# A change to a kernel

A Trainium2 kernel in raw Bass. Each change is traced through the code before it is run; then its result is given, and at the end why.

## The inputs

From the reference program:

~~~python
kernel_name = 'mk_metaformer_d2_conv_nchw256_r4_e4d76e'
~~~

The reference program's inputs, by name, type and shape:

~~~text
x: float32 [8, 64, 24, 24]
L0_conv_w11: float32 [32, 64]
L0_conv_g1: float32 [32]
L0_conv_b1: float32 [32]
L0_conv_m1: float32 [32]
L0_conv_v1: float32 [32]
L0_conv_w12: float32 [64, 496]
L0_conv_g2: float32 [64]
L0_conv_b2: float32 [64]
L0_conv_m2: float32 [64]
L0_conv_v2: float32 [64]
L0_conv_wfc: float32 [64, 128]
L0_conv_bfc: float32 [64]
L0_ffn_Wr: float32 [64, 8]
L0_ffn_br: float32 [8]
L0_ffn_W1: float32 [8, 64, 128]
L0_ffn_b1: float32 [8, 128]
L0_ffn_W2: float32 [8, 128, 64]
L0_ffn_b2: float32 [8, 64]
L0_ffn_gamma: float32 [64]
L0_ffn_beta: float32 [64]
L1_conv_w: float32 [64, 64, 3, 3]
L1_ffn_Wg: float32 [64, 8]
L1_ffn_bg: float32 [8]
L1_ffn_W1: float32 [8, 64, 256]
L1_ffn_b1: float32 [8, 256]
L1_ffn_W2: float32 [8, 256, 64]
L1_ffn_b2: float32 [8, 64]
~~~

## The kernel

This version passes the check below. Parts that the changes do not touch are left out, as marked.

~~~python
from contextlib import ExitStack
import numpy as np
import concourse.bass as bass
from concourse import mybir
BATCH, CH, HT, WD = 8, 64, 24, 24
PIX = HT * WD
MID = 32
EXP = 8
F0 = 128
F1 = 256
HID = F1 // 128
PAIRS = BATCH // 2
COLS = PAIRS * PIX
BANK = 384
# ... lines 15 to 26 stand in the diff
STAT = BANK // STATS
HALFPIX = PIX // 2
ROWS = HT // 2
GT = 4
TAPS = 9
# ... lines 32 to 34 left out
UNITS = EXP * HID
TEAM = 2
TEAMS = EXP // TEAM
BLOCKS = F1 // 64
F32 = mybir.dt.float32
# ... lines 40 to 44 left out
EARLY = {
    "center": 128, "piece_mean": STATS * 32, "bn1": 4, "bn2": 4, "bfc": 1, "stat_low": 1, "stat_rows": STATS * 128, "w11": 128,
    "l1_sum": 4 * 32, "w12": GT * CH, "half_rows": 4 * 128, "wfcy": 128, "wfcx": 128, "ident": 128,
    "turned": GT * 128,
}
MIX0 = {
    "wr": EXP, "br": EXP, "iota": EXP, "eye8": 8, "diag": 16, "half": BATCH,
# ... lines 52 to 58 stand in the diff
    out, at = {}, 0
    for name, n in table.items():
        out[name] = (at, at + n)
        at += n
# ... lines 63 to 70 stand in the diff
    return -(-(SPANS[q][0] + SPANS[q][1]) // BANK)
def images_for(c):
    return -(-(c + 1) * BANK // PIX)
def images_in(c):
    return c * BANK // PIX
def pieces(c):
    out, a = [], c * BANK
    while a < (c + 1) * BANK:
        p, y0 = a // PIX, a % PIX // WD
        ny = min(HT - y0, ((c + 1) * BANK - a) // WD)
        out.append((p, y0, ny))
# ... lines 82 to 89 stand in the diff
RING = 2
HELD = 4
BOTH_FROM = 7
GATE_LOADS = [[(0, 2), (2, 4), (4, 8)]] + [[(0, 8)]] * (len(SPANS) - 1)
LN_BANK = [[6, 7, 5, 0, 1, 6], [7, 6, 7, 6, 7, 5]]
BATCHES = [[[0], [1, 2], [3, 4, 5]], [[0, 1, 2], [3, 4], [5]]] + [[[0, 1, 2], [3, 4, 5]]] * 3
ROWS_AT = [0, 3, 6, 6, 6]
SUMS_BANK = [[6, 7, 0], [7, 6, 5]]
AMP_BANK = [2, 3]
Y_BANK = [4, 0]
FC_BANK = [5, 1]
SLOTS = 8
# ... lines 102 to 109 stand in the diff
def rooted_by(i, b):
    return len([k for k in range(b + 1) if (i, k) in ROOTED])
def sums_bank(i, b):
    return SUMS_BANK[i][b] if i < 2 else ln_bank(i, BATCHES[i][b][1])
def same_bank(i, c):
    return max([k for k in range(c) if ln_bank(i, k) == ln_bank(i, c)], default=None)
def ln_bank(i, c):
    if (i, c) == (3, 2):
        return GROUP_BANK[1]
    return LN_BANK[i][c] if i < 2 else GROUP_BANK[c // GCH] + (c % GCH + i) % 2
def second_mixture():
    at = [(q, g, b) for q in range(len(SPANS)) for g in range(TEAMS) for b in range(BLOCKS)]
    out = [("hidden", *at[n]) for n in range(2)]
    for n in range(0, STEPS, 2):
        out += [("hidden", *at[k]) for k in range(n + 2, min(n + 4, STEPS))] + [("down", *at[k]) for k in (n, n + 1)]
    return out
ORDER = {
    "PE": """
        unread 9, center 0 0, center 0 1, root 0 0, center 0 2, center 0 3, spread 0 0, root 0 1, amplify 0, center 0 4, center 0 5, spread 0 1, spread 0 2,
        l1 0, root 0 2, amplify 1, turned 0, spread 0 3, spread 0 4, spread 0 5, turned 1, turned 2, l1 1, products 0 0, products 0 1, amplify 2, turned 3,
        l1 2, products 0 2, products 0 3, spread_l1 0, spread_l1 1, products 1 0, amplify 3, products 1 1, products 1 2, products 1 3, products 2 0, l1 3,
        products 2 1, amplify 4, products 2 2, fc 0, fc 1, spread_l1 2, spread_l1 3, l1 4, products 2 3, products 3 0, amplify 5, products 3 1, products 3 2,
        products 3 3, center 1 0, center 1 1, fc 2, products 4 0, l1 5, products 4 1, products 4 2, center 1 2, products 4 3, fc 3, products 5 0, products 5 1,
        root 1 0, products 5 2, products 5 3, spread_l1 4, spread 1 0, spread_l1 5, spread 1 1, spread 1 2, fc 4, fc 5, center 1 3, center 1 4, center 1 5,
        root 1 1, root 1 2, warm 2, spread 1 3, spread 1 4, unread 3, spread 1 5, warm 2, route_logits, warm 2, route_loads, warm 2, route_picks, warm 4,
# ... lines 135 to 143 stand in the diff
        l1 0, l1 1, products 0 3, amplify 3, products 1 3, fc 0, fc 1, amplify 4, l1 2, l1 3, products 2 3, amplify 5, products 3 3, fc 2, fc 3, moments 1 0,
        moments 1 1, moments 1 2, l1 4, l1 5, root 1 0, products 4 3, products 5 3, fc 4, fc 5, moments 1 3, moments 1 4, moments 1 5, root 1 1, root 1 2,
        router, select 0, hidden0 0, select_scaled 0, hidden0 1, hidden0 2, hidden0 3, select 1, hidden0 4, hidden0 5, select_scaled 1, hidden0 6, hidden0 7,
        hidden0 8, hidden0 9, moments 2 0, moments 2 1, moments 2 2, hidden0 10, hidden0 11, hidden0 12, hidden0 13, hidden0 14, hidden0 15, table 0,
        moments 3 0, square 3 1, square 3 2, copy 3 1, copy 3 2, moments 2 3, root 3 0, moments 2 4, moments 2 5, root 2 1, moments 4 0, square 3 3,
        moments 4 1, square 4 2, copy 4 2, copy 3 3, root 4 0, moments 3 4, moments 3 5, root 3 1, table 1, mix 3, gate 0 2, mix 7, moments 4 3, moments 4 4,
        moments 4 5, mix 10, gate 1 2, mix 60,
    """,
    "DVE": """
        constants, root 0 0, spread 0 0, root 0 1, spread 0 1, spread 0 2, l1 0, root 0 2, shifted 0, shifted 1, shifted 2, shifted 3, spread 0 3, spread 0 4,
        l1 1, shifted 4, shifted 5, spread 0 5, shifted 6, shifted 7, l1_split 0, shifted 8, shifted 9, l1_split 1, spread_l1 0, l1 2, shifted 10, shifted 11, shifted 12, shifted 13,
# ... lines 155 to 157 left out
        shifted 45, shifted 46, l1_split 5, shifted 47, root 1 0, fc 3, spread_l1 4, spread 1 0, spread_l1 5, spread 1 1, spread 1 2, fc 4, fc 5, center_w2, root 1 1, root 1 2,
        spread 1 3, spread 1 4, spread 1 5, router, down0 0 1, down0 1 1, root 2 0, spread 2 0, spread 2 1, spread 2 2, down0 2 1, down0 3 1, root 3 0, spread 3 0, spread 3 1, spread 3 2, root 2 1, conv 0, spread 2 3,
        spread 2 4, conv 1, spread 2 5, root 4 0, spread 4 0, spread 4 1, spread 4 2, root 3 1, gate 0 0, gate 0 1, gate 0 2, gate 0 3, turn_all 0,
        spread 3 3, spread 3 4, spread 3 5, conv 2, mix 1, conv 3, mix 1, root 4 1, mix 1, spread 4 3, spread 4 4, spread 4 5, mix 1, gate 1 0, gate 1 1,
        gate 1 2, gate 1 3, mix 1, turn_all 1, mix 15,
    """,
}
def order(engine):
    mix = iter([step for step in second_mixture()
                if engine == "PE" or (engine == "ACT" and step[0] == "hidden")
                or (engine == "DVE" and step[0] == "down" and step[3] == BLOCKS - 1)])
    out = []
    for entry in ORDER[engine].split(","):
        name, *at = entry.split() or [""]
        at = [int(a) for a in at]
# ... lines 173 to 177 left out
def build(nc, x, early_in, mix0_in, late_in, gates_hbm, out):
# ... lines 179 to 182 left out
    with ctx:
        def sb(name, shape, dt=F32):
            return ctx.enter_context(nc.sbuf_tensor(name, shape, dt))
        def sem(name):
            return ctx.enter_context(nc.semaphore(name))
# ... lines 188 to 190 left out
        def E(name, rows=128):
            return early[0:rows, at_e[name][0]:at_e[name][1]]
        def M(name, rows=128):
            return mix0[0:rows, at_m[name][0]:at_m[name][1]]
        def L(name, rows=128):
            return late[0:rows, at_l[name][0]:at_l[name][1]]
        X = sb("X", [128, COLS])
        D = sb("D", [128, COLS])
        Q = sb("Q", [128, COLS])
        N = sb("N", [128, COLS])
# ... lines 201 to 219 left out
        gram = h1[:, :, 0:BANK]
        yraw = sb("yraw", [128, COLS])
# ... lines 222 to 237 left out
        w2sel = sb("w2sel", [128, BATCH, 2, CH])
        w2b1sel = sb("w2b1sel", [128, 4 * PAIRS, CH + 1])
        img = sb("img", [128, PAIRS, PADN])
        gB_odd = sb("gB_odd", [128, EXP * 512])
        lg, key, gcmp, gw, pick1 = (yraw[:, q * GN * EXP:(q + 1) * GN * EXP].rearrange("p (n e) -> p n e", e=EXP)
# ... lines 243 to 250 stand in the diff
        PS = ctx.enter_context(nc.psum_tensor("PS", [128, 8, 512], F32))
        def pair(k, n=BANK, lo=0, hi=128):
            return PS[lo:hi, 2 * k:2 * k + 2, 0:n]
        def psum(bank):
            return PS[:, bank, 0:BANK]
# ... lines 256 to 261 left out
        x_in = [sem(f"x_in{i}") for i in range(PAIRS)]
        first_ld, rows_ld, early_ld, mix0_ld, late_ld = sem("first_ld"), sem("rows_ld"), sem("early_ld"), sem("mix0_ld"), sem("late_ld")
        filled, still, second_x = sem("filled"), sem("still"), sem("second_x")
        bn_a, bn_b = sem("bn_a"), sem("bn_b")
        fold = sem("fold")
        epsset = sem("epsset")
        root = sem("root")
        rows_zero, sel_zero, sel_done = sem("rows_zero"), sem("sel_zero"), sem("sel_done")
        LN = [{k: sem(f"ln{i}_{k}") for k in
               ("centered", "squared", "copied", "summed", "rooted", "inverted", "spread", "normed")}
              for i in range(5)]
        amp_mm, amp_done = sem("amp_mm"), sem("amp_done")
        moved_in = [sem(f"moved_in{i}") for i in range(SLOTS)]
        moved_sw = [sem(f"moved_sw{i}") for i in range(SLOTS)]
        l1_mm, l1_max, l1_inv, l1_sq, l1_bc = sem("l1_mm"), sem("l1_max"), sem("l1_inv"), sem("l1_sq"), sem("l1_bc")
        l1_high, l1_rows, half_done = sem("l1_high"), sem("l1_rows"), sem("half_done")
        turned_mm, gram_done, y_mm, y_copied = sem("turned_mm"), sem("gram_done"), sem("y_mm"), sem("y_copied")
        y_scaled, y_act, fc_mm, x1_done = sem("y_scaled"), sem("y_act"), sem("fc_mm"), sem("x1_done")
        rt, rt_pe, rt_act = sem("rt"), sem("rt_pe"), sem("rt_act")
        w2_less = sem("w2_less")
        sel_w1, sel_w1p, sel_w2, sel_b1 = sem("sel_w1"), sem("sel_w1p"), sem("sel_w2"), sem("sel_b1")
        sel_w2p, sel_b1p = sem("sel_w2p"), sem("sel_b1p")
        f0_mm, f0_act, f0_out, f0_res = sem("f0_mm"), sem("f0_act"), sem("f0_out"), sem("f0_res")
        x2_done = sem("x2_done")
# ... lines 286 to 292 stand in the diff
        f1_out, o_mul, o_add = sem("f1_out"), sem("o_mul"), sem("o_add")
        stored = sem("stored")
        def down_bank(m):
            return 6 if m >= BOTH_FROM and m % 2 else 4
        def ring(n):
# ... lines 298 to 317 left out
        def _(sp):
            sp.dma_start(X[0:64, 0:PIX], xv[0, 0]).then_inc(x_in[0], 16)
            sp.dma_start(early[:, 0:at_e["stat_rows"][0]], early_in[:, 0:at_e["stat_rows"][0]]).then_inc(first_ld, 16)
            sp.dma_start(early[:, at_e["stat_rows"][0]:at_e["l1_sum"][0]], early_in[:, at_e["stat_rows"][0]:at_e["l1_sum"][0]]).then_inc(rows_ld, 16)
            for p in range(2, PAIRS):
                sp.dma_start(X[0:64, p * PIX:(p + 1) * PIX], xv[p, 0]).then_inc(x_in[p], 16)
            sp.dma_start(early[:, at_e["l1_sum"][0]:], early_in[:, at_e["l1_sum"][0]:]).then_inc(early_ld, 16)
            sp.dma_start(mix0[:, :], mix0_in).then_inc(mix0_ld, 16)
            for c in range(NCH):
                for t in range(GT if c else 0):
                    shift_group(sp, moved_in, c, t, (0, 1))
# ... lines 329 to 339 stand in the diff
                    for half in range(2):
                        src = gates_hbm[EXP * half + e0:EXP * half + e1, a:a + n].unsqueeze(0).to_broadcast([64, e1 - e0, n])
                        sp.dma_start(gB[q % 2][64 * half:64 * half + 64, e0:e1, 0:n], src).then_inc(gB_in[q][k], 16)
            def store(q):
                a, n = SPANS[q]
                sp.wait_ge(o_add, EXP * (q + 1))
                count = 0
                for p in range(a // PIX, -(-(a + n) // PIX)):
                    lo, hi = max(a, p * PIX), min(a + n, (p + 1) * PIX)
                    for half in range(2):
                        if half == 0 or q < len(SPANS) - 1:
                            sp.dma_start(ov[half][:, p, lo - p * PIX:hi - p * PIX], X[64 * half:64 * half + 64, lo:hi]).then_inc(stored, 16)
# ... lines 352 to 354 left out
            sp.wait_ge(f0_mm, 4 * PAIRS)
# ... lines 356 to 359 left out
            for q in range(len(SPANS)):
                if q + 2 < len(SPANS):
                    sp.wait_ge(o_mul, EXP * (q + 1))
                    gates_over_channels(q + 2)
                sent += store(q)
            sp.wait_ge(stored, 16 * sent)
        @block.tensor
        def _(pe):
            spare = [(4, filled, 1)]
            def center(i, c):
                if i == 0:
# ... lines 371 to 375 left out
                    if same_bank(0, c) is not None:
                        pe.wait_ge(LN[0]["normed"], same_bank(0, c) + 1)
                elif i == 1:
                    pe.wait_ge(x1_done, c + 1)
                    k = same_bank(1, c)
                    if k is None:
                        pe.wait_ge(LN[0]["normed"], max(k for k in range(NCH) if ln_bank(0, k) == ln_bank(1, c)) + 1)
                    elif batch_of(1, k) == batch_of(1, c):
                        pe.wait_ge(LN[1]["squared"], k + 1)
                        pe.wait_ge(LN[1]["copied"], k + 1)
                    else:
                        pe.wait_ge(LN[1]["normed"], k + 1)
                else:
# ... lines 389 to 395 left out
                    if k < 2 and i > 2:
                        pe.wait_ge(LN[i - 1]["normed"], GCH * g + k + 2)
                    if (i, c) == (3, 2):
                        pe.wait_ge(f0_act, 4 * PAIRS)
                    elif k == 2:
                        pe.wait_ge(LN[i]["squared"], c - 1)
                        pe.wait_ge(LN[i]["copied"], c - 1)
                pe.matmul(psum(ln_bank(i, c)), E("center"), X[:, chunk(c)], start=True, stop=True).then_inc(LN[i]["centered"], 1)
# ... lines 404 to 409 left out
            def warm(n, conv_read=0):
                pe.wait_ge(filled, 1)
                pe.wait_ge(first_ld, 16)
                pe.wait_ge(amp_done, 2 * NCH)
                if conv_read:
                    pe.wait_ge(x3_done, 1)
                for _ in range(n):
                    pe.matmul(PS[:, AMP_BANK[1], 0:256], fill[:, :], early[:, 0:256], start=True, stop=True, skip_group_check=True)
            def root_(i, b):
# ... lines 419 to 423 left out
                for c in cs:
                    if i != 2 and ln_bank(i, c) == bank:
                        pe.wait_ge(LN[i]["copied"], c + 1)
                mean = E("piece_mean").rearrange("p (k m) -> p k m", k=STATS)
                for k in range(STATS):
                    for j, c in enumerate(cs):
                        a = c * BANK + k * STAT
                        mm = pe.matmul(PS[32 * j:32 * j + 32, bank, BANK:BANK + STAT], mean[:, k], Q[:, a:a + STAT],
                                       start=k == 0, stop=k == STATS - 1, skip_group_check=True)
                mm.then_inc(LN[i]["summed"], 1)
            def spread(i, c):
                b = batch_of(i, c)
                cs = BATCHES[i][b]
                if (i, c) == (0, 0):
                    pe.wait_ge(rows_zero, 1)
                    pe.wait_ge(sel_done, GCH)
                pe.wait_ge(LN[i]["inverted"], b + 1)
                if i != 2:
# ... lines 442 to 449 stand in the diff
                for k in range(STATS):
                    mm = pe.matmul(PS[:, ln_bank(i, c), k * STAT:(k + 1) * STAT], stat_sel[:, cs.index(c), k],
                                   rows[:, ROWS_AT[i] + b, :], start=True, stop=True, skip_group_check=True)
                mm.then_inc(LN[i]["spread"], 1)
            def amplify(c):
                pe.wait_ge(rows_ld, 16)
                pe.wait_ge(LN[0]["normed"], c + 1)
# ... lines 457 to 459 left out
                for half in range(2):
                    q = slice(64 * half, 64 * half + 64)
                    pe.matmul(psum(AMP_BANK[half]), E("w11")[q], N[q, chunk(c)], start=True, stop=True).then_inc(amp_mm, 1)
            def l1(c):
                pe.wait_ge(early_ld, 16)
                pe.wait_ge(amp_done, 2 * c + 2)
                w = E("l1_sum").rearrange("p (k m) -> p k m", k=PIECES)
                for half in range(2):
                    for k in range(PIECES):
                        mm = pe.matmul(PS[32 * k:32 * k + 32, AMP_BANK[0], BANK:BANK + PIECE], w[:, half], amp[:, c, half, k * PIECE:(k + 1) * PIECE],
                                       start=half == 0, stop=half == 1, skip_group_check=True)
                mm.then_inc(l1_mm, 1)
                if c == NCH - 1:
                    spare.append((AMP_BANK[0], l1_max, NCH))
            def turned(t):
                pe.wait_ge(early_ld, 16)
                pe.wait_ge(amp_done, 2)
                pe.wait_ge(LN[0]["normed"], 3)
# ... lines 478 to 482 left out
            def products(c, t):
                pe.wait_ge(gram_done, 8 * c + 2 * t + 2)
                if t == 0 and c == 1:
                    pe.wait_ge(LN[0]["normed"], 4)
# ... lines 487 to 489 left out
                for half in range(2):
                    mm = pe.matmul(PS[64 * half:64 * half + 64, Y_BANK[c % 2], 0:BANK], w, gram[:, 2 * (t % 2) + half, :],
                                   start=t == 0, stop=t == GT - 1, skip_group_check=True)
                mm.then_inc(y_mm, 1)
                if t == GT - 1 and Y_BANK[c % 2] == spare[-1][0]:
                    spare.append((4, y_copied, c + 1))
            def spread_l1(c):
# ... lines 497 to 500 left out
                if c < 2:
                    pe.wait_ge(LN[0]["normed"], (3, 5)[c])
                else:
                    pe.wait_ge(x1_done, c - 1)
                for k in range(PIECES):
                    mm = pe.matmul(PS[:, FC_BANK[c % 2], k * PIECE:(k + 1) * PIECE], half_sel[:, k], rl1rows[:, c % 2, :], start=True, stop=True,
                                   skip_group_check=True)
                mm.then_inc(l1_bc, 1)
            def fc(c):
                pe.wait_ge(y_act, c + 1)
                pe.matmul(psum(FC_BANK[c % 2]), E("wfcx"), N[:, chunk(c)], start=True, stop=False)
                pe.matmul(psum(FC_BANK[c % 2]), E("wfcy"), yraw[:, chunk(c)], start=False, stop=True).then_inc(fc_mm, 1)
            def route_logits():
                pe.wait_ge(mix0_ld, 16)
                pe.wait_ge(rt, RT_SUM)
                for a in range(2):
                    mm = pe.matmul(PS[0:8, 4, 0:8], msum[:, a, :], M("wr"), start=a == 0, stop=a == 1)
                mm.then_inc(rt_pe, 1)
            def route_loads():
                pe.wait_ge(rt, RT_SOFT1)
                pe.matmul(PS[0:8, 4, 8:16], M("ones8", 8)[:, 0:8], r8[:, 4, :], start=True, stop=True).then_inc(rt_pe, 1)
# ... lines 522 to 525 left out
            def weights():
# ... lines 527 to 529 left out
                pe.matmul(PS[0:8, 5, 0:8], r8[:, 14, :], M("eye8", 8), start=True, stop=True,
                          skip_group_check=True).then_inc(rt_pe, 1)
            def bias():
                pe.wait_ge(rt, RT_WDT)
                pe.wait_ge(w2_less, 4)
                for half in range(2):
                    mm = pe.matmul(PS[64 * half:64 * half + 64, 5, 16:16 + PAIRS], M("b2", 8), wdT[:, PAIRS * half:PAIRS * half + PAIRS],
                                   start=True, stop=True, skip_group_check=True)
                mm.then_inc(rt_pe, 1)
            def hidden0(n):
# ... lines 540 to 544 left out
                pe.wait_ge(LN[1]["normed"], chunks_for(p))
# ... lines 546 to 548 left out
                if n < 8:
                    pe.wait_ge(LN[1]["normed"], NCH)
                for j in range(2):
                    a = p * PIX + j * HALFPIX
                    for half in range(2):
                        q = slice(64 * half, 64 * half + 64)
                        mm = pe.matmul(PS[:, 2 * hidden0_pair(n + half) + j, 0:HALFPIX], w1sel[q, p, k, :], N[q, a:a + HALFPIX],
                                       start=True, stop=True)
                        if j == 1:
                            mm.then_inc(f0_mm, 1)
                if n == 0:
                    spare.append((4, rt, RT_IDX))
            def down0(p, k):
# ... lines 562 to 568 left out
                for j in range(2):
                    for half in range(2):
                        mm = pe.matmul(PS[64 * half:64 * half + 64, 4 + j, 0:HALFPIX], w2sel[:, PAIRS * half + p, k, :],
                                       h0[:, 2 * k + half, j * HALFPIX:(j + 1) * HALFPIX], start=k == 0, stop=k == 1,
                                       skip_group_check=True)
                mm.then_inc(f0_out, 1)
                if k == 1:
                    spare.append((4, f0_res, p + 1))
            def conv(p):
                pe.wait_ge(late_ld, 16)
                pe.wait_ge(LN[3]["normed"], chunks_for(p))
# ... lines 580 to 583 left out
                elif p == 2:
                    pe.wait_ge(LN[3]["normed"], NCH)
                else:
                    pe.wait_ge(x3_done, p)
                w = L("conv").rearrange("p (t o) -> p t o", t=TAPS)
                iv = img[:, p, :].rearrange("p (y z) -> p y z", z=PADW)
                for tap in range(TAPS):
                    dy, dx = tap // 3, tap % 3
                    for half in range(2):
                        q = slice(64 * half, 64 * half + 64)
                        for j in range(2):
                            o = 64 * (half ^ j)
                            mm = pe.matmul(PS[o:o + 64, 2 * CONV_PAIR[p] + j, 0:HALFPIX], w[q, tap, :],
                                           iv[q, j * ROWS + dy:j * ROWS + dy + ROWS, dx:dx + WD],
                                           start=tap == 0, stop=tap == TAPS - 1, skip_group_check=True)
                mm.then_inc(conv_mm, 1)
                if CONV_PAIR[p] == 2:
                    spare.append((4, x3_done, p + 1))
            def logits(g, k):
# ... lines 603 to 623 stand in the diff
                pe.wait_ge(late_ld, 16)
                pe.wait_ge(LN[4]["normed"], chunks_under(q))
                if n < RING:
                    pe.wait_ge(x3_done, PAIRS // GROUPS)
                    if n == 1:
                        pe.wait_ge(LN[4]["normed"], GCH)
                else:
                    pe.wait_ge(f1_act, n - RING + 1)
                for half in range(2):
                    rows = slice(64 * half, 64 * half + 64)
                    for r in range(TEAM):
                        u = (TEAM * g + r) * F1 + 64 * b
                        mm = pe.matmul(PS[64 * r:64 * r + 64, 2 * ring(n) + half, 0:w], L("w1")[rows, u:u + 64], N[rows, a:a + w],
                                       start=True, stop=True, skip_group_check=True)
                mm.then_inc(f1_mm, 1)
            def down(q, g, b):
# ... lines 640 to 643 left out
                if b == 0:
                    last = [k for k in range(m) if down_bank(k) == down_bank(m)]
                    if last:
                        pe.wait_ge(o_mul, TEAM * (last[-1] + 1))
                    elif m == 0:
# ... lines 649 to 656 stand in the diff
                    for half in range(2):
                        mm = pe.matmul(PS[64 * half:64 * half + 64, down_bank(m) + r, 0:w], L("w2")[rows, u:u + CH],
                                       hid(n, half)[rows, 0:w], start=b == 0, stop=b == BLOCKS - 1, skip_group_check=True)
                mm.then_inc(f1_out, 1)
# ... lines 661 to 667 stand in the diff
                    part[name](*at)
        @block.scalar
        def _(act):
            def load_table(function):
                act.activation(unread[:, :], eps[:, 0:1], function)
            def constants():
# ... lines 674 to 678 left out
                act.activation(bnw[:, 0:1], E("bn1")[:, 3:4], ACT.Sqrt, bias=eps[:, 1:2]).then_inc(bn_a, 1)
                act.activation(bnw[:, 4:5], E("bn2")[:, 3:4], ACT.Sqrt, bias=eps[:, 1:2]).then_inc(bn_a, 1)
# ... lines 681 to 690 left out
            def copy(i, c):
                act.wait_ge(LN[i]["centered"], c + 1)
                act.activation(cols(D, c), psum(ln_bank(i, c)), ACT.Copy).then_inc(LN[i]["copied"], 1)
# ... lines 694 to 709 left out
            def l1(c):
# ... lines 711 to 715 left out
                act.activation(rl1high[:, :], rl1sq[:, c % 2, :], ACT.Copy, scale=E("stat_low")).then_inc(l1_high, 1)
            def products(c, t):
                if t == GT - 1:
                    act.wait_ge(y_mm, GT * (c + 1))
                    act.activation(cols(yraw, c), psum(Y_BANK[c % 2]), ACT.Copy).then_inc(y_copied, 1)
            def fc(c):
                act.wait_ge(y_scaled, c + 1)
                act.activation(cols(yraw, c), cols(yraw, c), ACT.Relu, bias=bnw[:, 7:8], scale=bnw[:, 6:7]).then_inc(y_act, 1)
# ... lines 724 to 741 left out
            def select_scaled(p):
                for half in range(2):
                    b = PAIRS * half + p
                    for k in range(2):
# ... lines 746 to 749 left out
                        act.activation(w2sel[:, b, k, :], w2b1sel[:, n, 0:CH], ACT.Copy, scale=wk).then_inc(sel_w2, 1)
            def hidden0(n):
# ... lines 752 to 756 left out
                act.activation(two(h0[:, 2 * k + half, :]), pair(hidden0_pair(n), HALFPIX), ACT.Gelu,
                               bias=w2b1sel[:, 2 * (2 * p + half) + k, CH:CH + 1]).then_inc(f0_act, 1)
            def gate(g, k):
                if k == 2:
                    act.wait_ge(gt, GT_ALL * g + GT_APART)
                    act.activation(apart[:, 1, :], apart[:, 0, :], ACT.Tanh, scale=0.5).then_inc(gt_act, 1)
            def hidden(q, g, b):
# ... lines 764 to 771 left out
                act.activation(h2[n // 2 % 2][:, 2 * (n % 2):2 * (n % 2) + 2, 0:w], pair(ring(n), w), ACT.Gelu,
                               bias=L("b1")[:, BLOCKS * g + b:BLOCKS * g + b + 1]).then_inc(f1_act, 1)
            part = {"constants": constants, "moments": moments, "square": square, "copy": copy, "root": root_, "table": table,
                    "amplify": amplify, "l1": l1,
                    "products": products, "fc": fc, "router": router, "select": select, "select_scaled": select_scaled, "hidden0": hidden0, "gate": gate,
                    "hidden": hidden}
            for name, *at in order("ACT"):
                if name in part:
                    part[name](*at)
# ... lines 781 to 784 left out
        def _(pool):
# ... lines 786 to 791 left out
            for j in range(GCH):
                one = slice(32 * j, 32 * j + 32)
                pool.tensor_copy(stat_sel[one, j], E("stat_rows")[one].rearrange("p (k m) -> p k m", k=STATS)).then_inc(sel_done, 1)
            pool.wait_ge(sel_done, GCH)
            pool.wait_ge(early_ld, 16)
            pool.tensor_copy(half_sel[:, :, :], E("half_rows").rearrange("p (k m) -> p k m", k=PIECES)).then_inc(half_done, 1)
            for c in range(1, NCH):
                for t in range(GT):
                    behind = GT * c + t - 2
                    if behind >= GT:
                        pool.wait_ge(moved_in[behind % SLOTS], landed_by(behind))
                    if (c, t) == (1, GT - 1):
# ... lines 804 to 809 stand in the diff
                b = PAIRS + p
                w1 = M("w1").rearrange("p (e f) -> p e f", e=EXP)
                for k in range(2):
                    e = pool.value_load(picki[0:1, 2 * b + k:2 * b + k + 1], min_val=0, max_val=EXP - 1)
                    pool.tensor_copy(w1sel[64:128, p, k, :], w1[64:128, bass.ds(e, 1), :]).then_inc(sel_w1p, 1)
# ... lines 815 to 817 left out
            for p in range(PAIRS // 2, PAIRS):
                for half in range(2):
                    b = PAIRS * half + p
                    for k in range(2):
# ... lines 822 to 827 left out
                        pool.tensor_scalar(w2sel[:, b, k, :], w2b1sel[:, 2 * PAIRS + n, 0:CH], wk, None, ALU.mult).then_inc(sel_w2p, 1)
        @block.vector
        def _(ve):
# ... lines 831 to 837 left out
            step = {}
            def then(ins, s=rt):
                ins.then_inc(s, 1)
                step[s.name] = step.get(s.name, 0) + 1
                ve.wait_ge(s, step[s.name])
# ... lines 843 to 855 left out
            def root_(i, b):
# ... lines 857 to 864 left out
                src = PS[0:32 * GCH, sums_bank(i, b), BANK:BANK + STAT]
# ... lines 866 to 880 left out
            def spread(i, c):
                ve.wait_ge(LN[i]["spread"], c + 1)
                if i == 2:
                    ve.wait_ge(f0_res, images_for(c))
                    ve.scalar_tensor_tensor(out=cols(N, c), in0=psum(ln_bank(i, c)), scalar=M("gamma"), in1=cols(D, c),
                                            op0=ALU.mult, op1=ALU.mult).then_inc(LN[2]["normed"], 1)
                    ve.wait_ge(LN[2]["normed"], c + 1)
                    ve.scalar_tensor_tensor(out=cols(X, c), in0=cols(N, c), scalar=M("beta"), in1=cols(X, c),
                                            op0=ALU.add, op1=ALU.add).then_inc(x2_done, 1)
                    return
                ve.wait_ge(LN[i]["copied"], c + 1)
                if i == 1:
# ... lines 893 to 897 left out
                    last.then_inc(LN[1]["normed"], 1)
                elif i == 3:
# ... lines 900 to 906 left out
                    last.then_inc(LN[3]["normed"], 1)
                else:
                    ve.tensor_tensor(cols(N, c), psum(ln_bank(i, c)), cols(D, c), ALU.mult).then_inc(LN[i]["normed"], 1)
            def l1(c):
# ... lines 911 to 915 left out
                ve.tensor_scalar(rl1[:, :], PS[0:32 * PIECES, AMP_BANK[0], BANK:BANK + PIECE], 1e-12, None, ALU.max).then_inc(l1_max, 1)
# ... lines 917 to 924 left out
            def shifted(n):
# ... lines 926 to 928 left out
                if c == 0:
                    ve.wait_ge(turned_mm, n + 1)
                    src = psum(TURNED_BANK[half])
                else:
                    ve.wait_ge(moved_in[k % SLOTS], landed_by(k))
                    ve.wait_ge(moved_sw[k % SLOTS], landed_by(k))
                    src = moved[:, k % SLOTS, half, :]
# ... lines 936 to 939 left out
            def spread_l1(c):
                ve.wait_ge(y_copied, c + 1)
                ve.wait_ge(l1_bc, c + 1)
                ve.tensor_tensor(cols(yraw, c), psum(FC_BANK[c % 2]), cols(yraw, c), ALU.mult).then_inc(y_scaled, 1)
            def fc(c):
                ve.wait_ge(fc_mm, c + 1)
                ve.scalar_tensor_tensor(out=cols(X, c), in0=psum(FC_BANK[c % 2]), scalar=E("bfc"), in1=cols(X, c),
                                        op0=ALU.add, op1=ALU.add).then_inc(x1_done, 1)
            def center_w2():
                ve.wait_ge(mix0_ld, 16)
                w2b1 = M("w2b1").rearrange("p (e n) -> p e n", e=EXP)
                ve.tensor_reduce(w2sum[:, 0:EXP], w2b1[:, :, 0:CH], AX, ALU.add).then_inc(w2_less, 1)
                ve.tensor_reduce(w2sum[0:8, EXP:EXP + 1], M("b2", 8), AX, ALU.add).then_inc(w2_less, 1)
                ve.wait_ge(w2_less, 2)
                ve.scalar_tensor_tensor(out=w2b1[:, :, 0:CH], in0=w2sum[:, 0:EXP].unsqueeze(2).to_broadcast([128, EXP, CH]), scalar=-1.0 / CH,
                                        in1=w2b1[:, :, 0:CH], op0=ALU.mult, op1=ALU.add).then_inc(w2_less, 1)
                ve.scalar_tensor_tensor(out=M("b2", 8), in0=w2sum[0:8, EXP:EXP + 1].to_broadcast([8, CH]), scalar=-1.0 / CH,
                                        in1=M("b2", 8), op0=ALU.mult, op1=ALU.add).then_inc(w2_less, 1)
            def router():
                ve.wait_ge(mix0_ld, 16)
                ve.wait_ge(LN[1]["normed"], NCH)
# ... lines 961 to 1014 left out
                assert step[rt.name] == RT_B2
# ... lines 1016 to 1023 left out
            def down0(p, k):
                if k == 1:
                    ve.wait_ge(f0_out, 2 * p + 2)
                    ve.scalar_tensor_tensor(out=icols(D, p), in0=pair(2, HALFPIX), scalar=b2sel[:, p:p + 1],
                                            in1=icols(N, p), op0=ALU.add, op1=ALU.add).then_inc(f0_res, 1)
            def conv(p):
                ve.wait_ge(conv_mm, p + 1)
                for j in range(2):
                    a = p * PIX + j * HALFPIX
                    for lo, hi in ([(0, 128)], [(0, 64), (64, 128)])[j]:
                        o = 64 * j - lo if j else 0
                        last = ve.scalar_tensor_tensor(out=X[lo:hi, a:a + HALFPIX], in0=PS[o:o + hi - lo, 2 * CONV_PAIR[p] + j, 0:HALFPIX],
                                                       scalar=1.0 / TAPS, in1=X[lo:hi, a:a + HALFPIX], op0=ALU.mult, op1=ALU.add)
                last.then_inc(x3_done, 1)
            def gate(g, k):
                wide = [128, GN, EXP]
                order = L("order").unsqueeze(1).to_broadcast(wide)
# ... lines 1041 to 1048 stand in the diff
                                          ALU.subtract), gt)
                elif k == 1:
                    then(ve.scalar_tensor_tensor(out=key[:, :, :], in0=gcmp[:, :, :], scalar=0.0, in1=order, op0=ALU.is_equal,
                                                 op1=ALU.mult), gt)
                    then(ve.tensor_reduce(gmx[:, 1, :], key[:, :, :], AX, ALU.max), gt)
                    then(ve.tensor_tensor(pick1[:, :, :], key[:, :, :], gmx[:, 1, :].unsqueeze(2).to_broadcast(wide),
                                          ALU.is_equal), gt)
                    then(ve.scalar_tensor_tensor(out=lg[:, :, :], in0=pick1[:, :, :], scalar=-FAR, in1=lg[:, :, :],
                                                 op0=ALU.mult, op1=ALU.add), gt)
                elif k == 2:
                    second = gmx[:, 2, :].unsqueeze(2).to_broadcast(wide)
                    then(ve.tensor_reduce(gmx[:, 2, :], lg[:, :, :], AX, ALU.max), gt)
                    then(ve.tensor_tensor(apart[:, 0, :], gmx[:, 2, :], gmx[:, 0, :], ALU.subtract), gt)
                    assert step[gt.name] == GT_ALL * g + GT_APART
                    then(ve.tensor_tensor(key[:, :, :], lg[:, :, :], second, ALU.is_equal), gt)
                    then(ve.tensor_tensor(key[:, :, :], key[:, :, :], order, ALU.mult), gt)
                    then(ve.tensor_reduce(gmx[:, 1, :], key[:, :, :], AX, ALU.max), gt)
                    then(ve.tensor_tensor(key[:, :, :], key[:, :, :], gmx[:, 1, :].unsqueeze(2).to_broadcast(wide),
                                          ALU.is_equal), gt)
                else:
                    ve.wait_ge(gt_act, g + 1)
                    for r in range(2):
# ... lines 1071 to 1083 stand in the diff
                m = TEAMS * q + g
                a, w = SPANS[q]
                for k, (e0, _) in enumerate(GATE_LOADS[q]):
                    if e0 // TEAM == g:
# ... lines 1088 to 1091 left out
                for r in range(TEAM):
                    e = TEAM * g + r
                    ve.scalar_tensor_tensor(out=tmp[r][:, 0:w], in0=PS[:, down_bank(m) + r, 0:w], scalar=L("b2")[:, e:e + 1],
                                            in1=gB[q % 2][:, e, 0:w], op0=ALU.add, op1=ALU.mult).then_inc(o_mul, 1)
                for r in range(TEAM):
# ... lines 1097 to 1099 left out
                    ve.tensor_tensor(X[:, a:a + w], tmp[r][:, 0:w], X[:, a:a + w], ALU.add).then_inc(o_add, 1)
            part = {"constants": constants, "root": root_, "spread": spread,
                    "l1": l1, "l1_split": l1_split, "shifted": shifted, "spread_l1": spread_l1, "fc": fc,
                    "center_w2": center_w2, "router": router, "down0": down0, "conv": conv, "gate": gate, "turn_all": turn_all, "down": down}
            for name, *at in order("DVE"):
                if name in part:
                    part[name](*at)
def halves(a):
    return np.concatenate([a, a], axis=0)
# ... lines 1109 to 1115 left out
def pack(table, parts):
    at, n = places(table)
# ... lines 1118 to 1125 left out
def gram_weights(w12):
    first, second = np.triu_indices(MID, k=1)
    number = np.zeros((MID, MID), np.int64)
    number[first, second] = np.arange(len(first))
    out = np.zeros((128, GT, CH), np.float32)
# ... lines 1131 to 1137 left out
def packed(v):
    piece_mean = np.zeros((2, 64, STATS, 2, 16), np.float32)
    stat_rows = np.zeros((4, 2, 16, STATS, 2, 64), np.float32)
    for k in range(STATS):
        for half in range(2):
            piece_mean[half, :, k, :, 2 * k + half] = 1 / CH
            stat_rows[:, :, 2 * k + half, k, half, :] = 1
    l1_sum = np.zeros((128, PIECES, 32), np.float32)
    half_rows = np.zeros((4, 32, PIECES, 2, 64), np.float32)
    for k in range(PIECES):
        l1_sum[:, k, k] = l1_sum[:, k, 16 + k] = MID / 128
        for half in range(2):
            half_rows[k, half, k, half, :] = half_rows[k, 16 + half, k, half, :] = 1
    turned = np.zeros((128, GT, 4, MID), np.float32)
    for t in range(GT):
# ... lines 1153 to 1160 stand in the diff
        "center": blockdiag(np.eye(CH, dtype=np.float32) - np.float32(1 / CH)),
        "piece_mean": np.reshape(piece_mean, (128, -1)),
        "stat_rows": np.reshape(stat_rows, (128, -1)),
        "stat_low": np.reshape(np.repeat([[0, 1]] * 4, 16), (128, 1)).astype(np.float32),
        "ident": np.eye(128, dtype=np.float32),
        "turned": turned,
        "w11": halves(np.concatenate([v["L0_conv_w11"].T] * 4, axis=1)),
        "bn1": np.concatenate([np.stack([v[f"L0_conv_{q}1"] for q in "gbmv"], axis=1)] * 4, axis=0),
        "bn2": halves(np.stack([v[f"L0_conv_{q}2"] for q in "gbmv"], axis=1)),
        "bfc": halves(column(v["L0_conv_bfc"])),
        "l1_sum": np.reshape(l1_sum, (128, -1)),
        "half_rows": np.reshape(half_rows, (128, -1)),
        "w12": gram_weights(v["L0_conv_w12"]),
        "wfcy": blockdiag(v["L0_conv_wfc"][:, 0:CH].T),
        "wfcx": blockdiag(v["L0_conv_wfc"][:, CH:2 * CH].T),
    })
    mix0 = pack(MIX0, {
        "wr": halves(v["L0_ffn_Wr"]),
        "br": np.stack([v["L0_ffn_br"]] * 8),
        "iota": np.stack([np.arange(EXP, dtype=np.float32)] * 8),
        "eye8": np.eye(8, dtype=np.float32),
        "diag": diag,
        "half": np.repeat(np.eye(2, dtype=np.float32), 64, axis=0).repeat(PAIRS, axis=1),
        "ones8": np.ones((8, 128), np.float32),
        "b2": v["L0_ffn_b2"],
# ... lines 1186 to 1201 left out
def kernel(**inputs):
# ... lines 1203 to 1210 left out
    gates_hbm = nc.dram_tensor("gates_hbm", (2 * EXP, COLS), F32, kind="Internal").ap()
    build(nc, *aps, gates_hbm, out)
    return run_bass_kernel_spmd(nc, [arrays], core_ids=[0]).results[0]["out"]
~~~

## The check

Each version is built for the chip and then run in the instruction-level simulator with its race detector on. The run must end, and the outputs must be finite and agree with the reference within bounds. A version can fail by a data race, a semaphore race, a deadlock, NaN or inf, wrong values, a read of memory that it has not written, or a refusal by the build. The simulator fills memory that was never written with NaN and refuses most reads of bytes that still belong to an earlier tile. The race detector takes semaphore waits and drains, with what follows from them, as order. Queue order serves between TensorE's matmuls and transposes, except in the row-tile case below; on another engine it does not order a compute instruction's write after an earlier compute instruction's read, whatever the distance. It also counts as data races, when nothing orders them, two engines on one PSUM bank and 32-partition quadrant, reads included; two matmuls from different row tiles of one tiling mode into one bank and quadrant; and two Pool instructions in which different Q7 cores both read or both write the same 16 partitions, the cores being counted from each operand's start partition. A wait on an engine's compute instruction covers its earlier compute instructions. Most reads of SBUF or PSUM bytes last written under another tensor's name are refused, padding included.

## Change 1, to the kernel above

~~~diff
--- before.py
+++ after.py
@@ -15,12 +15,10 @@
 TILE = 128
 NT = COLS // TILE
 NCH = COLS // BANK
-CT = BANK // TILE
 GROUPS = 2
 GCH = NCH // GROUPS
 GCOLS = COLS // GROUPS
-GTILES = NT // GROUPS
-GN = 2 * GTILES
+GN = 2 * NT // GROUPS
 PIECES = 4
 PIECE = BANK // PIECES
 STATS = 3
@@ -52,7 +50,7 @@
     "ones8": 128, "b2": CH, "gamma": 1, "beta": 1, "w1": EXP * F0, "w2b1": EXP * (CH + 1),
 }
 LATE = {
-    "conv": TAPS * CH, "wg": 2 * EXP, "bg": EXP, "order": EXP, "b1": UNITS, "b2": EXP,
+    "conv": TAPS * CH, "wg": 32, "bg": EXP, "order": EXP, "b1": UNITS, "b2": EXP,
     "w1": EXP * F1, "w2": UNITS * CH,
 }
 def places(table):
@@ -63,8 +61,6 @@
     return out, at
 def chunk(c):
     return slice(c * BANK, (c + 1) * BANK)
-def tiles(c):
-    return range(CT * c, CT * (c + 1))
 def chunks_for(p):
     return -(-(p + 1) * PIX // BANK)
 def chunks_under(q):
@@ -82,8 +78,10 @@
         a += ny * WD
     return out
 RT_SUM, RT_L1, RT_SOFT1, RT_PICKED, RT_L2, RT_IDX, RT_DIFF, RT_WD, RT_WB, RT_WDT, RT_B2 = 1, 3, 5, 11, 12, 13, 15, 21, 22, 23, 24
-GT_LOGITS, GT_APART, GT_ALL = 1, 9, 18
+GT_LOGITS, GT_APART, GT_ALL = 1, 10, 19
 GATE_PIECES = 4
+GATE_PIECE = BANK // GATE_PIECES
+GATES_OUT = 16 * 2 * GATE_PIECES
 FAR = 3e38
 SPANS = [(0, 512), (512, 512), (1024, 512), (1536, 512), (2048, 256)]
 STEPS = len(SPANS) * TEAMS * BLOCKS
@@ -102,8 +100,7 @@
 TURNED_BANK = [5, 7]
 GROUP_BANK = [0, 6]
 CONV_PAIR = [1, 2, 3, 3]
-LOGIT_BANK = [5, 6]
-TURN_BANK = [6, 7]
+LOGIT_BANK = [4, 6]
 def batch_of(i, c):
     return next(b for b, cs in enumerate(BATCHES[i]) if c in cs)
 ROOTED = [(0, 0), (0, 1), (0, 2), (1, 0), (1, 1), (1, 2), (2, 1), (3, 0), (3, 1), (4, 0)]
@@ -135,9 +132,9 @@
         hidden0 0, weights, unread 5, hidden0 2, bias, down0 0 0, hidden0 4, down0 0 1, hidden0 6, down0 1 0, hidden0 8, down0 1 1, hidden0 10, root 2 0, down0 2 0, hidden0 12, down0 2 1, spread 2 0, spread 2 1, hidden0 14, spread 2 2,
         center 3 0, center 3 1, center 3 2, down0 3 0, down0 3 1, root 3 0, unread 3, root 2 1, spread 3 0, spread 3 1, spread 3 2, conv 0,
         spread 2 3, spread 2 4, conv 1, center 4 0, spread 2 5, center 3 3, center 4 1, center 4 2, center 3 4, root 4 0, center 3 5, unread 3, root 3 1,
-        spread 4 0, spread 4 1, warm 2 1, spread 4 2, mix 1, logits 0 0, logits 0 1, mix 1, logits 0 2, mix 7, turn_all 0, spread 3 3, spread 3 4,
+        spread 4 0, spread 4 1, warm 2 1, spread 4 2, mix 1, logits 0 0, logits 0 1, mix 1, logits 0 2, mix 7, spread 3 3, spread 3 4,
         spread 3 5, mix 1, conv 2, mix 2, conv 3, mix 4, center 4 3, center 4 4, mix 2, center 4 5, mix 4, root 4 1, mix 6, spread 4 3, spread 4 4,
-        mix 4, spread 4 5, mix 2, logits 1 0, logits 1 1, logits 1 2, mix 8, turn_all 1, mix 118,
+        mix 4, spread 4 5, mix 2, logits 1 0, logits 1 1, logits 1 2, mix 126,
     """,
     "ACT": """
         constants, moments 0 0, root 0 0, moments 0 1, moments 0 2, moments 0 3, root 0 1, amplify 0, moments 0 4, moments 0 5, root 0 2, amplify 1, amplify 2,
@@ -243,8 +240,8 @@
                                     for q in range(5))
         gmx = sb("gmx", [128, 3, GN])
         apart = sb("apart", [128, 4, GN])
-        gw_flat = yraw[:, 3 * GN * EXP:5 * GN * EXP]
-        gT = yraw[0:96, 5 * GN * EXP:5 * GN * EXP + GCOLS // 3].rearrange("p (q n) -> p q n", q=3)
+        gw_wide = sb("gw_wide", [128, 2 * GCH * GATE_PIECE])
+        gT = sb("gT", [128, 2 * GCH * GATE_PIECE])
         gB = [moved[:, :, :, :].rearrange("p s a n -> p (s a n)")[:, 0:EXP * 512].rearrange("p (e n) -> p e n", e=EXP),
               gB_odd[:, :].rearrange("p (e n) -> p e n", e=EXP)]
         h2 = [h1, h0]
@@ -286,7 +283,7 @@
         img0 = sem("img0")
         conv_mm, x3_done = sem("conv_mm"), sem("x3_done")
         lg_mm, gt, gt_act = sem("lg_mm"), sem("gt"), sem("gt_act")
-        gT_mm, gT_done = sem("gT_mm"), sem("gT_done")
+        wide_zero, gT_done = sem("wide_zero"), sem("gT_done")
         gates_out = [sem(f"gates_out{g}") for g in range(GROUPS)]
         gB_in = [[sem(f"gB_in{q}_{k}") for k in range(len(GATE_LOADS[q]))] for q in range(len(SPANS))]
         f1_mm, f1_act = sem("f1_mm"), sem("f1_act")
@@ -329,11 +326,13 @@
             sp.wait_ge(moved_sw[(GT * NCH - 1) % SLOTS], landed_by(GT * NCH - 1))
             sp.dma_start(late[:, :], late_in).then_inc(late_ld, 16)
             def gates_to_hbm(g):
-                sp.wait_ge(gT_done, 3 * (g + 1))
-                dst = gates_hbm[:, GCOLS * g:GCOLS * (g + 1)].rearrange("e (q k n) -> k e q n", q=3, k=3)
-                for k in range(3):
-                    sp.dma_start(dst[k], gT[32 * k:32 * k + 2 * EXP]).then_inc(gates_out[g], 16)
-                sp.wait_ge(gates_out[g], 48)
+                sp.wait_ge(gT_done, g + 1)
+                for half in range(2):
+                    dst = gates_hbm[EXP * half:EXP * half + EXP, GCOLS * g:GCOLS * (g + 1)].rearrange("e (c k n) -> k e c n", k=GATE_PIECES, n=GATE_PIECE)
+                    for k in range(GATE_PIECES):
+                        src = gT[32 * k:32 * k + EXP, GCH * GATE_PIECE * half:GCH * GATE_PIECE * (half + 1)].rearrange("e (c n) -> e c n", n=GATE_PIECE)
+                        sp.dma_start(dst[k], src).then_inc(gates_out[g], 16)
+                sp.wait_ge(gates_out[g], GATES_OUT)
             def gates_over_channels(q):
                 a, n = SPANS[q]
                 for k, (e0, e1) in enumerate(GATE_LOADS[q]):
@@ -442,8 +441,6 @@
                     pe.wait_ge(LN[i]["copied"], cs[-1] + 1)
                 if (i, c) == (2, GCH):
                     pe.wait_ge(LN[3]["normed"], GCH)
-                if i == 3 and c >= GCH:
-                    pe.wait_ge(gT_done, 3)
                 k = same_bank(i, c)
                 if k in cs:
                     pe.wait_ge(LN[i]["normed"], k + 1)
@@ -603,21 +600,14 @@
                 pe.wait_ge(late_ld, 16)
                 pe.wait_ge(x3_done, PAIRS // GROUPS * (g + 1))
                 pe.wait_ge(LN[4]["normed"], GCH * (g + 1) if g else k + 1)
-                for t in tiles(GCH * g + k):
-                    n = 2 * (t - GTILES * g)
-                    mm = pe.matmul(PS[:, LOGIT_BANK[g], EXP * n:EXP * (n + 2)], N[:, t * TILE:(t + 1) * TILE], L("wg"), start=True, stop=True)
+                for half in range(2):
+                    at = slice(64 * half, 64 * half + 64)
+                    for n in range(GATE_PIECES):
+                        a = (GCH * g + k) * BANK + n * GATE_PIECE
+                        mm = pe.matmul(PS[32 * n:32 * n + 32, LOGIT_BANK[g] + half, k * GATE_PIECE:(k + 1) * GATE_PIECE], L("wg")[at],
+                                       N[at, a:a + GATE_PIECE], start=True, stop=True, skip_group_check=True)
                 if k == GCH - 1:
                     mm.then_inc(lg_mm, 1)
-            def turn_all(g):
-                pe.wait_ge(gt, GT_ALL * (g + 1))
-                if g == 0:
-                    pe.wait_ge(LN[3]["copied"], NCH)
-                else:
-                    pe.wait_ge(LN[4]["normed"], NCH)
-                for t in range(GTILES):
-                    mm = pe.matmul(PS[32 * (t % 3):32 * (t % 3) + 32, TURN_BANK[g], t // 3 * TILE:(t // 3 + 1) * TILE],
-                                   gw_flat[:, 2 * EXP * t:2 * EXP * (t + 2)], E("ident"), start=True, stop=True, skip_group_check=True)
-                mm.then_inc(gT_mm, 3)
             def hidden(q, g, b):
                 n = (TEAMS * q + g) * BLOCKS + b
                 a, w = SPANS[q]
@@ -649,8 +639,7 @@
                         pe.wait_ge(x3_done, PAIRS // GROUPS)
                         pe.wait_ge(gt, GT_LOGITS)
                     else:
-                        pe.wait_ge(gT_done, 3 * GROUPS)
-                        pe.wait_ge(LN[4]["normed"], NCH)
+                        pe.wait_ge(gt, GT_ALL + GT_LOGITS)
                 u = (BLOCKS * g + b) * CH
                 for r in range(TEAM):
                     rows = slice(64 * r, 64 * r + 64)
@@ -661,7 +650,7 @@
             part = {"center": center, "root": root_, "spread": spread, "amplify": amplify, "l1": l1, "turned": turned,
                     "products": products, "spread_l1": spread_l1, "fc": fc, "route_logits": route_logits, "route_loads": route_loads,
                     "route_picks": route_picks, "weights": weights, "bias": bias, "unread": unread, "warm": warm, "hidden0": hidden0,
-                    "down0": down0, "conv": conv, "logits": logits, "turn_all": turn_all, "hidden": hidden,
+                    "down0": down0, "conv": conv, "logits": logits, "hidden": hidden,
                     "down": down}
             for name, *at in order("PE"):
                 if name in part:
@@ -804,6 +793,8 @@
                         pool.wait_ge(still, 1)
                     shift_group(pool, moved_sw, c, t, (2, 3))
             pool.wait_ge(img0, 1)
+            pool.memset(gw_wide[:, :], 0.0).then_inc(wide_zero, 1)
+            pool.wait_ge(wide_zero, 1)
             pool.wait_ge(mix0_ld, 16)
             pool.wait_ge(rt, RT_IDX)
             for p in range(PAIRS):
@@ -1041,8 +1032,11 @@
                 if k == 0:
                     ve.wait_ge(lg_mm, g + 1)
                     if g:
-                        ve.wait_ge(gT_mm, 3)
-                    raw = PS[:, LOGIT_BANK[g], 0:GN * EXP].rearrange("p (n e) -> p n e", e=EXP)
+                        ve.wait_ge(gates_out[0], GATES_OUT)
+                    n = GCH * GATE_PIECE
+                    then(ve.transpose(gT[:, :].rearrange("p (h n) -> p h n", h=2), PS[:, LOGIT_BANK[g]:LOGIT_BANK[g] + 2, 0:n]), gt)
+                    assert step[gt.name] == GT_ALL * g + GT_LOGITS
+                    raw = gT[:, :].rearrange("p (n e) -> p n e", e=32)[:, :, 0:EXP]
                     then(ve.tensor_tensor(lg[:, :, :], raw, L("bg").unsqueeze(1).to_broadcast(wide), ALU.add), gt)
                     then(ve.tensor_reduce(gmx[:, 0, :], lg[:, :, :], AX, ALU.max), gt)
                     then(ve.tensor_tensor(gcmp[:, :, :], lg[:, :, :], gmx[:, 0, :].unsqueeze(2).to_broadcast(wide),
@@ -1071,13 +1065,12 @@
                         then(ve.tensor_scalar(apart[:, 2 + r, :], apart[:, 1, :], (-0.5, 0.5)[r], 0.5, ALU.mult, ALU.add), gt)
                     then(ve.tensor_tensor(gw[:, :, :], pick1[:, :, :], apart[:, 2, :].unsqueeze(2).to_broadcast(wide), ALU.mult), gt)
                     then(ve.tensor_tensor(key[:, :, :], key[:, :, :], apart[:, 3, :].unsqueeze(2).to_broadcast(wide), ALU.mult), gt)
-                    then(ve.tensor_tensor(gw[:, :, :], gw[:, :, :], key[:, :, :], ALU.add), gt)
+                    ve.wait_ge(wide_zero, 1)
+                    then(ve.tensor_tensor(gw_wide[:, :].rearrange("p (n e) -> p n e", e=32)[:, :, 0:EXP], gw[:, :, :], key[:, :, :], ALU.add), gt)
                     assert step[gt.name] == GT_ALL * (g + 1)
             def turn_all(g):
-                if g:
-                    ve.wait_ge(gates_out[0], 48)
-                ve.wait_ge(gT_mm, 3 * (g + 1))
-                ve.tensor_copy(gT[:, :, :], PS[0:96, TURN_BANK[g], 0:3 * TILE].rearrange("p (q n) -> p q n", q=3)).then_inc(gT_done, 3)
+                ve.transpose(gT[:, :], gw_wide[:, :]).then_inc(gT_done, 1)
+                ve.wait_ge(gT_done, g + 1)
             def down(q, g, b):
                 if b < BLOCKS - 1:
                     return
@@ -1153,8 +1146,8 @@
         for s in range(4):
             for i in range(MID):
                 turned[shift_of(t, s) + i, t, s, i] = 1
-    wg = np.zeros((2, 64, 2, EXP), np.float32)
-    wg[0, :, 0] = wg[1, :, 1] = v["L1_ffn_Wg"]
+    wg = np.zeros((2, 64, 32), np.float32)
+    wg[:, :, 0:EXP] = v["L1_ffn_Wg"]
     diag = np.zeros((8, BATCH, 2), np.float32)
     diag[np.arange(8), np.arange(8)] = 1
     early = pack(EARLY, {
~~~

### Trace

1. Inventory, in diff order.
 - Constants: `CT`, `GTILES` and `tiles` go. `GN = 2 * NT // GROUPS`, still 18.
 - LATE `wg` grows from 16 to 32 columns.
 - `GT_APART` 10, `GT_ALL` 19, `GATE_PIECE` 96, `GATES_OUT` 128.
 - `LOGIT_BANK = [4, 6]`, now two banks per group. `TURN_BANK` goes, and so does PE `turn_all`, with its 8 mix steps folded into `mix 126`.
 - New SBUF `gw_wide` and `gT`, [128, 576] each. Semaphore `wide_zero` replaces `gT_mm`.
 - SP: eight stores per group.
 - PE: the `gT_done` wait in `spread` is dropped, `logits` is rewritten, and `down` has a new first wait for bank 6.
 - Pool: memset of `gw_wide`.
 - DVE: a transpose out of PSUM in `gate`, a wide store, and a transpose in `turn_all`.
 - Host: `wg` becomes (2, 64, 32).

2. Mix count. PE mixes before `logits 1 0` are 1+1+7+1+2+4+2+4+6+4+2 = 34. With 126 that gives 160 = 80 hidden + 80 down. No step is lost.

3. Logit geometry. For half, n, k the output is `PS[32n:32n+32, LOGIT_BANK[g]+half, 96k:96k+96]`, the stationary operand [64, 32], the moving one [64, 96]. n=0, k=0 fills partitions 0-31, columns 0-95. n=3, k=2 fills 96-127, columns 192-287. Together they cover 128 partitions by 288 columns of both banks, exactly what the transpose reads. No unwritten PSUM is read. Start partitions 0/64 and 0/32/64/96 are legal tile positions.

4. Do two row tiles meet in one bank and quadrant? Half 0 (rows 0-63) writes only bank 4 or 6, half 1 only 5 or 7. `start=True` clears bits, not data, so the k=0 columns survive k=1. The split by bank separates the row tiles.

5. Prior users of banks 4 and 5 (g=0). `conv 1` wrote both with both row tiles. `logits` waits `x3_done >= 2`, which follows DVE's reads of that conv. `unread 3` may use bank 4 through `spare`; its body is left out, but it is TensorE work, queued earlier, and no unread follows `logits 0 0`. LN groups use banks 0, 1, 6, 7. The hidden ring body is left out; its waits (`x3_done` for n=0, `LN[4]["normed"]` for n=1) fit banks 2,3 and 0,1, which the ring also had before.

6. Prior users of 6 and 7 (g=1). LN4 chunks 3, 4, 5 sit in 6, 7, 6, and root 4 1 in bank 7. `wait_ge(LN[4]["normed"], 6)` closes these, since DVE's normed write follows copied and spread. conv 2 and 3 are closed by `x3_done >= 4`.

7. Later writers. `down` m=0 writes banks 4,5 after `gt >= 1`. Is step 1 the end of the PSUM read? The transpose is the first `then`, and only it reads PSUM, so yes. m=7 is the first on bank 6 (`m >= BOTH_FROM and m % 2`) and waits `gt >= 20`, which is g=1's transpose. The dropped `LN[4]["normed"]` wait is implied through `logits 1`. m=1..6 stay in bank 4 under `o_mul`. Down 28 stands near PE position 60, beyond the 34 before logits 1, so that wait cannot cycle.

8. Removed waits. `spread 3 c>=3` waited for `gT_done` because the old turning used bank 6; nothing turns there now. Spread 3 3..5 still wait `inverted`, and the `copied` wait stands. Gate 1's `gT_mm` wait guarded bank 6 against a write that no longer exists. Old DVE `turn_all 1` waited `gates_out[0]`; that wait moved earlier, to gate 1 k=0, before the first rewrite of `gT`.

9. Can that earlier wait hang? `gates_out[0]` rises once SP passes `gT_done >= 1`, set by `turn_all 0`, earlier on DVE than `gate 1 0`. SP's calls between the loops are left out; the printed loop's `gates_over_channels(2)` and `o_mul` waits come later, and spans 0 and 1 (columns 0-1023) need only group 0. Nothing printed makes group 0's store depend on gate 1. Eight DMAs × 16 = 128 = `GATES_OUT`, and waiting for the full total leaves no ambiguous intermediate count.

10. `gt` count. k=0: transpose, add, max, subtract = 4. k=1: four, 8. k=2: max 9, apart 10, matching `GT_APART`; four more, 14. k=3: two scalars 16, gw 17, key 18, wide 19 = `GT_ALL`. For g=1 the first is 20. All asserts hold, and ACT waits 10 and 29.

11. Values. Block transposition gives `gT[32n+i, 288*half+96k+32s+e]` = logit e of column a+32s+i. The view with e=32 has 18 rows indexed (half, k, s), agreeing with GN; `[:, :, 0:EXP]` selects the real logits. The return transpose puts gate e at `gT[32n+e, 288*half+96k+32s+i]`. The store takes rows 32k..32k+7 and columns as (c n), to `(c k n)`: offset 384c+96k+n. For c=2, k=3, n=95 that is 1151, the last column of the group. The experts of a half land in rows 8·half onward, as `gates_over_channels` reads.

12. New buffers. `gw_wide` columns 8-31 of each block come from Pool's memset; DVE waits `wide_zero >= 1` before writing and then reads after `then`. Gate 1 rewriting it follows `turn_all 0`, which ends with `ve.wait_ge(gT_done, 1)`. `turn_all` overwriting `gT` after the raw read is ordered by the add's `then` wait. Pool waits for its own memset; its full span keeps each core on its own 16 partitions.

13. Is the transpose legal? The Trainium skill's VectorE page gives the DVE transpose as independent 32×32 blocks, and 288 = 9·32 and 576 = 18·32, so no block straddles a bank. The skill's PSUM page lets VectorE read PSUM at any dtype. One PSUM input, SBUF output. The skill does not say whether fp32 and a three-dimensional pattern are accepted by this instruction's builder; this stays the residual risk.

14. Host. `wg` has 4096 elements = 128·32, both halves equal, padding zero. The line that passes it to `pack` is left out; others use `(128, -1)`. `places` shifts the rest of `late` consistently.

15. Space. Growth is 2304+2304+64 = 4672 bytes per partition. Several tensors are left out, so a total cannot be formed; the printed large ones leave room below about 208 KiB.

16. Weighing. No unordered access and no miscount was found. The riskiest new access is DVE's transpose of banks 4-5 against `down` m=0, closed by `pe.wait_ge(gt, GT_LOGITS)`; the other risk is the builder's view of that operand. The forecast is a pass.

Verdict before the run: it passes the check (chance of passing: 82 in 100).

### Result

The version passed the check. It also gave the right result on a Trainium2 chip.

## Why change 1 passed

A near version failed with a data race:

~~~text
RaceCondition: Serialization hazard (Pool instruction with Q7 core 4 writing SBUF partitions 64-79 then Pool instruction with Q7 core 0 writing SBUF partitions 64-79): the earlier instruction is Pool instruction #52 and engine Pool is only synchronized with Pool instructions through #11 when the current instruction issues; two Q7 cores both reading, or both writing, the same 16 SBUF partitions at the same time can corrupt data and hang the Pool engine (seen on trn2 hardware). Make the Pool engine wait for the earlier instruction's completion before it issues the current one.
Earlier instruction:
[cut]
~~~

From that version to this one:

~~~diff
--- before.py
+++ after.py
@@ -795,4 +795,5 @@
             pool.wait_ge(img0, 1)
             pool.memset(gw_wide[:, :], 0.0).then_inc(wide_zero, 1)
+            pool.wait_ge(wide_zero, 1)
             pool.wait_ge(mix0_ld, 16)
             pool.wait_ge(rt, RT_IDX)
~~~

The fragile place is on Pool, where `pool.memset(gw_wide[:, :], 0.0)` is followed by `pool.tensor_copy(w1sel[64:128, p, k, :], ...)`. The memset starts at partition 0, so core 4 writes partitions 64-79. The copy starts at partition 64, so core 0 writes those same partitions.

The two tensors differ, and the hazard does not need shared bytes. By the message and the check's statement, two Q7 cores both writing the same 16 partitions must be ordered. The cores are counted from each operand's start partition. The GPSIMD page adds that consecutive Pool instructions are no barrier between the cores.

The line that keeps it right is `pool.wait_ge(wide_zero, 1)`, directly after the memset. It is the only differing line. Without it, the near version was refused for "Q7 core 4 writing SBUF partitions 64-79 then ... Q7 core 0 writing SBUF partitions 64-79". Pool was synchronized with itself only through #11, while the earlier instruction was #52. The message as printed does not name the operations; #52 is likely the memset and the later one likely the first `w1sel` copy.

The waits on `mix0_ld` and `rt` that follow do not cover the memset: its completion is signalled on `wide_zero` alone. DVE waits on that semaphore only in `gate`, after the `rt` steps.

The trace in hindsight. The forecast was right. Step 12 quotes the deciding wait, but its reason misses the hazard.

Step 12: "its full span keeps each core on its own 16 partitions" holds for the memset alone. The next copy, `w1sel[64:128, ...]`, puts core 0 on 64-79, where the memset uses core 4. Step 12 never looked at that neighbour.

Step 8: "guarded bank 6 against a write that no longer exists" is incomplete: the removed matmuls also read `gw_flat`, which gate 1 rewrites. On PE they preceded `logits 1`, so `lg_mm` already covered both.

The result settles step 13's doubt about the PSUM transpose and step 15's space. Step 15's claim of room, step 14's packing, and parts of steps 5 and 9 rested on left-out lines.

The counts 34, 160, 19, 29, 128, 1151 and 4672 recount correctly.

To carry over. When a Pool instruction is added, compare the start partitions of its operands with those of the next Pool instructions, even on unrelated tensors. If different Q7 cores would both write, or both read, the same 16 partitions, Pool needs a wait or an explicit drain that covers the earlier one's completion.
